# A change to a kernel

A Trainium2 kernel in Tile for eight cores. Each change is traced through the code before it is run; then its result is given, and at the end why.

## The reference

~~~python
import numpy as np
import jax
import jax.numpy as jnp
def _softmax(x, axis=-1):
    return jax.nn.softmax(x, axis=axis)
def _gelu(x):
    return jax.nn.gelu(x, approximate=True)
def _silu(x):
    return jax.nn.silu(x)
def _sigmoid(x):
    return jax.nn.sigmoid(x)
def _layernorm(x, axis=-1, eps=1e-5):
    m = jnp.mean(x, axis=axis, keepdims=True)
    v = jnp.var(x, axis=axis, keepdims=True)
    return (x - m) / jnp.sqrt(v + eps)
def _scatter_add(tgt, idx, src, axis=0):
    return tgt.at[idx].add(src)
def _segment_sum(src, seg, n):
    return jax.ops.segment_sum(src, seg, n)
kernel_name = 'mk_adj_resnorm_d2_adj_512_899bd4'
def setup_float32(seed: int = 0):
    np.random.seed(seed)
    _w = jnp.asarray
    def _rec_inputs():
        import jax
        import jax.numpy as jnp
        _gk = jax.random.key(0)
        x = -0.0003929 + 0.9999 * jax.random.normal(jax.random.fold_in(_gk, 1), (32, 512, 512), jnp.float32)
        _a = jax.random.bernoulli(jax.random.fold_in(_gk, 2), 0.03125, (512, 512))
        _a = jnp.logical_or(_a, jnp.eye(512, dtype=bool))
        _af = _a.astype(jnp.float32)
        _af = _af * jax.random.uniform(jax.random.fold_in(_gk, 3), (512, 512), jnp.float32, 0.05, 1)
        adj = _af
        return x, adj
    x, adj = _rec_inputs()
    def _L0_gnn_setup():
        import jax, jax.numpy as jnp
        import numpy as np
        B, N, D, O = (8, 4096, 512, 512)
        key = jax.random.key(0)
        k1, k2, k3, k4 = jax.random.split(key, 4)
        x = jax.random.normal(k1, (B, N, D), dtype=jnp.float32)
        adj = jax.random.uniform(k2, (N, N), dtype=jnp.float32)
        weight = jax.random.normal(k3, (D, O), dtype=jnp.float32) * 0.02
        bias = jax.random.normal(k4, (O,), dtype=jnp.float32) * 0.02
        return {'x': x, 'adj': adj, 'weight': weight, 'bias': bias}
    _L0_gnn_all = _L0_gnn_setup()
    _L0_gnn_in = {k: v for k, v in _L0_gnn_all.items() if k in ('weight', 'bias', )}
    del _L0_gnn_all
    def _L1_gnn_setup():
        import jax, jax.numpy as jnp
        import numpy as np
        B, N, D, H = (16, 1025, 512, 8)
        LN_EPS = 1e-05
        def _make_mask(key, n):
            n_proto = n - 1
            adj = jax.random.bernoulli(key, 0.03, (n_proto, n_proto)).astype(jnp.float32)
            adj = jnp.clip(adj + adj.T + jnp.eye(n_proto, dtype=jnp.float32), 0.0, 1.0)
            mask = jnp.zeros((n, n), dtype=jnp.float32)
            mask = mask.at[0, :].set(1.0).at[:, 0].set(1.0)
            mask = mask.at[1:, 1:].set(adj)
            return mask
        key = jax.random.key(0)
        ks = jax.random.split(key, 7)
        s = 1.0 / np.sqrt(D)
        return {'x': jax.random.normal(ks[0], (B, N, D), dtype=jnp.float32), 'w_qkv': jax.random.uniform(ks[1], (D, 3 * D), dtype=jnp.float32, minval=-s, maxval=s), 'w_proj': jax.random.uniform(ks[2], (D, D), dtype=jnp.float32, minval=-s, maxval=s), 'b_proj': jnp.zeros((D,), dtype=jnp.float32), 'ln_gamma': jnp.ones((D,), dtype=jnp.float32), 'ln_beta': jnp.zeros((D,), dtype=jnp.float32), 'attn_mask': _make_mask(ks[3], N)}
    _L1_gnn_all = _L1_gnn_setup()
    _L1_gnn_in = {k: v for k, v in _L1_gnn_all.items() if k in ('w_qkv', 'w_proj', 'b_proj', 'ln_gamma', 'ln_beta', )}
    del _L1_gnn_all
    return {
        "x": x,
        "adj": adj,
        "L0_gnn_weight": _L0_gnn_in["weight"],
        "L0_gnn_bias": _L0_gnn_in["bias"],
        "L1_gnn_w_qkv": _L1_gnn_in["w_qkv"],
        "L1_gnn_w_proj": _L1_gnn_in["w_proj"],
        "L1_gnn_b_proj": _L1_gnn_in["b_proj"],
        "L1_gnn_ln_gamma": _L1_gnn_in["ln_gamma"],
        "L1_gnn_ln_beta": _L1_gnn_in["ln_beta"],
    }
def reference_float32(x, adj, L0_gnn_weight, L0_gnn_bias, L1_gnn_w_qkv, L1_gnn_w_proj, L1_gnn_b_proj, L1_gnn_ln_gamma, L1_gnn_ln_beta):
    import jax
    import jax.numpy as jnp
    def _L0_gnn_ref(x, adj, weight, bias):
        import jax, jax.numpy as jnp
        import numpy as np
        B, N, D, O = (8, 4096, 512, 512)
        y = jnp.einsum('nm,bmd->bnd', adj, x)
        out = jnp.einsum('bnd,do->bno', y, weight) + bias
        return out
    def _L1_gnn_ref(x, w_qkv, w_proj, b_proj, ln_gamma, ln_beta, attn_mask):
        import jax, jax.numpy as jnp
        import numpy as np
        B, N, D, H = (16, 1025, 512, 8)
        LN_EPS = 1e-05
        def _make_mask(key, n):
            n_proto = n - 1
            adj = jax.random.bernoulli(key, 0.03, (n_proto, n_proto)).astype(jnp.float32)
            adj = jnp.clip(adj + adj.T + jnp.eye(n_proto, dtype=jnp.float32), 0.0, 1.0)
            mask = jnp.zeros((n, n), dtype=jnp.float32)
            mask = mask.at[0, :].set(1.0).at[:, 0].set(1.0)
            mask = mask.at[1:, 1:].set(adj)
            return mask
        b, n, d = x.shape
        hd = d // H
        scale = hd ** (-0.5)
        qkv = (x @ w_qkv).reshape(b, n, 3, H, hd).transpose(2, 0, 3, 1, 4)
        q, k, v = (qkv[0], qkv[1], qkv[2])
        attn = jnp.einsum('bhnd,bhmd->bhnm', q, k) * scale
        attn = jnp.where(attn_mask[None, None] == 0, -jnp.inf, attn)
        attn = jax.nn.softmax(attn, axis=-1)
        o = jnp.einsum('bhnm,bhmd->bhnd', attn, v).transpose(0, 2, 1, 3).reshape(b, n, d)
        o = o @ w_proj + b_proj
        mu = jnp.mean(o, axis=-1, keepdims=True)
        var = jnp.mean(jnp.square(o - mu), axis=-1, keepdims=True)
        ln = (o - mu) * jax.lax.rsqrt(var + LN_EPS) * ln_gamma + ln_beta
        return o + ln
    x = _layernorm(x + _L0_gnn_ref(x, adj, L0_gnn_weight, L0_gnn_bias), axis=-1)
    x = _layernorm(x + _L1_gnn_ref(x, L1_gnn_w_qkv, L1_gnn_w_proj, L1_gnn_b_proj, L1_gnn_ln_gamma, L1_gnn_ln_beta, adj), axis=-1)
    return x
_drawn_inputs = setup_float32
def setup_float32(seed=0):
    import zlib
    import numpy as np
    out = dict(_drawn_inputs(seed))
    spreads = {'L1_gnn_b_proj': (0.0, 0.1), 'L1_gnn_ln_gamma': (1.0, 0.2), 'L1_gnn_ln_beta': (0.0, 0.1)}
    factors = {}
    for name, (base, spread) in spreads.items():
        noise = np.random.default_rng([zlib.crc32(name.encode()), seed]).standard_normal(out[name].shape)
        drawn = base * np.exp(spread * noise) if base else spread * noise
        out[name] = jnp.asarray(drawn.astype(out[name].dtype))
    for name, factor in factors.items():
        out[name] = (out[name] * factor).astype(out[name].dtype)
    return out
def setup_inputs():
    return {k: jnp.asarray(v).astype(jnp.bfloat16) for k, v in setup_float32(0).items()}
def reference(**inputs):
    out = reference_float32(**{k: v.astype(jnp.float32) for k, v in inputs.items()})
    return jax.tree.map(lambda v: v.astype(jnp.bfloat16), out)
~~~

## The kernel

This version passes the check below.

~~~python
import concourse.bass as bass
from concourse import mybir
from concourse.masks import make_identity
BF = mybir.dt.bfloat16
F32 = mybir.dt.float32
AF = mybir.ActivationFunctionType
OP = mybir.AluOpType
P = 128
D = 512
NT = 4
NB = 4
H = 8
HD = 64
EPS = 1e-5
def input_shard_spec():
    return {"x": (("core_a", "core_b", "hbm"), None, None)}
def kernel(tc, ins, outs):
    nc = tc.nc
    x, adj = ins["x"], ins["adj"]
    out = outs[0]
    PS = bass.MemoryType.PSUM
    from contextlib import ExitStack
    with ExitStack() as es:
        const = es.enter_context(tc.tile_pool(name="const", bufs=1))
        work = es.enter_context(tc.tile_pool(name="work", bufs=2))
        prob = es.enter_context(tc.tile_pool(name="prob", bufs=3))
        small = es.enter_context(tc.tile_pool(name="small", bufs=4))
        recvp = es.enter_context(tc.tile_pool(name="recv", bufs=1))
        work1 = es.enter_context(tc.tile_pool(name="work1", bufs=1))
        ps_s = es.enter_context(tc.tile_pool(name="ps_s", bufs=2, space=PS))
        ps_o = es.enter_context(tc.tile_pool(name="ps_o", bufs=1, space=PS))
        ps_g = es.enter_context(tc.tile_pool(name="ps_g", bufs=2, space=PS))
        ident = const.tile([P, P], BF, name="ident")
        make_identity(nc, ident[:])
        adj_sb = const.tile([P, NT, D], BF, name="adj_sb")
        nc.sync.dma_start(out=adj_sb[:], in_=adj[:, :].rearrange("(t p) m -> p t m", p=P))
        xs = []
        for b in range(NB):
            xt = const.tile([P, NT, D], BF, name=f"x{b}")
            (nc.scalar if b == 0 else nc.sync).dma_start(
                out=xt[:], in_=x[b, :, :].rearrange("(t p) d -> p t d", p=P))
            xs.append(xt)
            if b == 0:
                w0 = const.tile([P, NT, D], BF, name="w0")
                nc.scalar.dma_start(out=w0[:], in_=ins["L0_gnn_weight"][:, :].rearrange("(t p) o -> p t o", p=P))
                wq = const.tile([P, NT, 3 * D], BF, name="wq")
                nc.scalar.dma_start(out=wq[:], in_=ins["L1_gnn_w_qkv"][:, :].rearrange("(t p) o -> p t o", p=P))
                b0 = const.tile([P, D], BF, name="b0")
                nc.sync.dma_start(out=b0[:], in_=ins["L0_gnn_bias"][:].partition_broadcast(P))
        wp = const.tile([P, NT, D], BF, name="wp")
        nc.sync.dma_start(out=wp[:], in_=ins["L1_gnn_w_proj"][:, :].rearrange("(t p) o -> p t o", p=P))
        bp = const.tile([1, D], BF, name="bp")
        nc.sync.dma_start(out=bp[:], in_=ins["L1_gnn_b_proj"][:].unsqueeze(0))
        gam = const.tile([P, D], BF, name="gam")
        nc.sync.dma_start(out=gam[:], in_=ins["L1_gnn_ln_gamma"][:].partition_broadcast(P))
        bet = const.tile([P, D], BF, name="bet")
        nc.sync.dma_start(out=bet[:], in_=ins["L1_gnn_ln_beta"][:].partition_broadcast(P))
        ones_row = const.tile([1, P], BF, name="ones_row")
        nc.vector.memset(ones_row[:], 1.0)
        mhalf = const.tile([P, NT], F32, name="mhalf")
        nc.vector.memset(mhalf[:], -0.5)
        adjT = const.tile([P, NT, D], BF, name="adjT")
        maskT = const.tile([P, NT, D], BF, name="maskT")
        for m in range(NT):
            pt = ps_g.tile([P, NT, P], BF, name="pt", tag="g")
            for n in range(NT):
                nc.tensor.transpose(pt[:, n, :], adj_sb[:, n, m * P:(m + 1) * P], ident[:])
            nc.vector.tensor_copy(adjT[:, m, :], pt[:].rearrange("p n q -> p (n q)"))
            nc.vector.tensor_scalar(maskT[:, m, :], adjT[:, m, :], 0.0, None, OP.not_equal)
        wpc = const.tile([P, NT, D], BF, name="wpc")
        for t in range(NT):
            st = small.tile([P, 6], F32, name="wst")
            nc.vector.bn_stats(st[:], wp[:, t, :])
            mv = small.tile([P, 2], F32, name="wmv")
            nc.vector.bn_aggr(mv[:], st[:])
            nc.vector.tensor_scalar(wpc[:, t, :], wp[:, t, :], mv[:, 0:1], None, OP.subtract)
        bst = small.tile([1, 6], F32, name="bst")
        nc.vector.bn_stats(bst[:], bp[:])
        bmv = small.tile([1, 2], F32, name="bmv")
        nc.vector.bn_aggr(bmv[:], bst[:])
        bpc = const.tile([1, D], BF, name="bpc")
        nc.vector.tensor_scalar(bpc[:], bp[:], bmv[:, 0:1], None, OP.subtract)
        V = [const.tile([P, NT, H, HD + 1], BF, name=f"V{i}") for i in range(2)]
        for i in range(2):
            nc.gpsimd.memset(V[i][:, :, :, HD:HD + 1], 1.0)
        def rstd_of(var, n, name):
            r = small.tile([P, n], F32, name=name)
            nc.gpsimd.tensor_scalar(r[:], var, EPS, None, OP.add)
            nc.gpsimd.tensor_tensor(r[:], r[:], mhalf[:, :n], OP.pow)
            return r
        for b in range(NB):
            xt = xs[b]
            yT = work.tile([P, NT, D], BF, name="yT")
            for d in range(NT):
                pg = ps_g.tile([P, D], F32, name="pg", tag="g")
                for m in range(NT):
                    nc.tensor.matmul(pg[:], xt[:, m, d * P:(d + 1) * P], adjT[:, m, :],
                                     start=(m == 0), stop=(m == NT - 1))
                nc.scalar.copy(yT[:, d, :], pg[:])
            xb = work1.tile([P, NT, D], BF, name="xb")
            x1 = work.tile([P, NT, D], BF, name="x1")
            pre = work.tile([P, NT, D], BF, name="pre")
            mv1 = small.tile([P, NT, 2], F32, name="mv1")
            for n in range(NT):
                nc.gpsimd.tensor_tensor(xb[:, n, :], xt[:, n, :], b0[:], OP.add)
                pg = ps_g.tile([P, D], F32, name="pg", tag="g")
                for d in range(NT):
                    nc.tensor.matmul(pg[:], yT[:, d, n * P:(n + 1) * P], w0[:, d, :],
                                     start=(d == 0), stop=(d == NT - 1))
                nc.vector.tensor_tensor(pre[:, n, :], pg[:], xb[:, n, :], OP.add)
                st = small.tile([P, 6], F32, name="st1")
                nc.vector.bn_stats(st[:], pre[:, n, :])
                nc.vector.bn_aggr(mv1[:, n, :], st[:])
            r1 = rstd_of(mv1[:, :, 1], NT, "r1")
            x1T = work.tile([P, NT, D], BF, name="x1T")
            x1b = work.tile([P, NT, D], BF, name="x1b")
            for n in range(NT):
                nc.gpsimd.tensor_scalar(x1[:, n, :], pre[:, n, :], mv1[:, n, 0:1], r1[:, n:n + 1],
                                        OP.subtract, OP.mult)
                nc.gpsimd.tensor_tensor(x1b[:, n, :], x1[:, n, :], bet[:], OP.add)
            for d in range(NT):
                pt = ps_g.tile([P, NT, P], BF, name="pt", tag="g")
                for n in range(NT):
                    nc.tensor.transpose(pt[:, n, :], x1[:, n, d * P:(d + 1) * P], ident[:])
                nc.vector.tensor_copy(x1T[:, d, :], pt[:].rearrange("p n q -> p (n q)"))
            qT = work.tile([P, NT, D], BF, name="qT")
            kT = work.tile([P, NT, D], BF, name="kT")
            v = V[b % 2]
            for j in range(NT):
                for dst, off, eng in ((qT, 0, 0), (kT, D, 1)):
                    pg = ps_g.tile([P, D], F32, name="pg", tag="g")
                    for d in range(NT):
                        nc.tensor.matmul(pg[:], wq[:, d, off + j * P: off + (j + 1) * P], x1T[:, d, :],
                                         start=(d == 0), stop=(d == NT - 1))
                    if eng == 0:
                        nc.scalar.copy(dst[:, j, :], pg[:])
                    else:
                        nc.vector.tensor_copy(dst[:, j, :], pg[:])
            for n in range(NT):
                pg = ps_g.tile([P, D], F32, name="pg", tag="g")
                for d in range(NT):
                    nc.tensor.matmul(pg[:], x1T[:, d, n * P:(n + 1) * P], wq[:, d, 2 * D:3 * D],
                                     start=(d == 0), stop=(d == NT - 1))
                nc.scalar.copy(v[:, n, :, 0:HD], pg[:].rearrange("p (h e) -> p h e", h=H))
            O = work1.tile([P, NT, H, HD], BF, name="O")
            for j in range(NT):
                pr = prob.tile([P, NT, 2, D], BF, name="pr")
                for k in range(NT):
                    ps = ps_s.tile([P, 2, D], F32, name="ps")
                    for e in range(2):
                        nc.tensor.matmul(ps[:, e, :], kT[e * HD:(e + 1) * HD, j, k * P:(k + 1) * P],
                                         qT[e * HD:(e + 1) * HD, j, :], start=True, stop=True)
                    nc.scalar.activation(pr[:, k, :, :], ps[:], AF.Exp, scale=HD ** -0.5)
                    nc.vector.tensor_tensor(
                        pr[:, k, :, :], pr[:, k, :, :],
                        maskT[:, k, :].unsqueeze(1).to_broadcast([P, 2, D]), OP.mult)
                po = ps_o.tile([P, 2, D], F32, name="po")
                pov = po[:, :, 0:NT * (HD + 1)].rearrange("p e (q c) -> p e q c", q=NT)
                for e in range(2):
                    for q in range(NT):
                        for k in range(NT):
                            nc.tensor.matmul(pov[:, e, q, :], pr[:, k, e, q * P:(q + 1) * P],
                                             v[:, k, 2 * j + e, :], start=(k == 0), stop=(k == NT - 1))
                rd = small.tile([P, 2, NT], F32, name="rd")
                nc.vector.reciprocal(rd[:], pov[:, :, :, HD])
                nc.vector.tensor_tensor(
                    O[:, :, 2 * j:2 * j + 2, :].rearrange("p q e c -> p e q c"),
                    pov[:, :, :, 0:HD],
                    rd[:].unsqueeze(3).to_broadcast([P, 2, NT, HD]), OP.mult)
            OT = work1.tile([P, NT, D], BF, name="OT")
            for j in range(NT):
                pt = ps_g.tile([P, NT, P], BF, name="pt", tag="g")
                for q in range(NT):
                    nc.tensor.transpose(pt[:, q, :], O[:, q, 2 * j:2 * j + 2, :].rearrange("p e c -> p (e c)"), ident[:])
                nc.vector.tensor_copy(OT[:, j, :], pt[:].rearrange("p n q -> p (n q)"))
            z = work1.tile([P, NT, D], BF, name="z")
            res = work.tile([P, NT, D], BF, name="res")
            mv2 = small.tile([P, NT, 2], F32, name="mv2")
            for q in range(NT):
                pg = ps_g.tile([P, D], F32, name="pg", tag="g")
                for j in range(NT):
                    nc.tensor.matmul(pg[:], OT[:, j, q * P:(q + 1) * P], wpc[:, j, :],
                                     start=(j == 0), stop=False)
                nc.tensor.matmul(pg[:], ones_row[:], bpc[:], start=False, stop=True)
                st = small.tile([P, 6], F32, name="st2")
                nc.vector.bn_stats(st[:], pg[:])
                mva = small.tile([P, 2], F32, name="mva")
                nc.vector.bn_aggr(mva[:], st[:])
                ra = rstd_of(mva[:, 1:2], 1, "ra")
                p1 = work.tile([P, D], BF, name="p1")
                nc.vector.tensor_tensor(p1[:], pg[:], gam[:], OP.mult)
                p2 = work.tile([P, D], BF, name="p2")
                nc.vector.scalar_tensor_tensor(p2[:], p1[:], ra[:, 0:1], pg[:], OP.mult, OP.add)
                nc.gpsimd.tensor_tensor(z[:, q, :], p2[:], x1b[:, q, :], OP.add)
                st = small.tile([P, 6], F32, name="st3")
                nc.vector.bn_stats(st[:], z[:, q, :])
                nc.vector.bn_aggr(mv2[:, q, :], st[:])
            r2 = rstd_of(mv2[:, :, 1], NT, "r2")
            for q in range(NT):
                nc.gpsimd.tensor_scalar(res[:, q, :], z[:, q, :], mv2[:, q, 0:1], r2[:, q:q + 1],
                                        OP.subtract, OP.mult)
            every = recvp.tile([P, 8, NT * D], BF, name="every")
            with tc.collective(replica_groups=[list(range(8))], shared_outs=[every[:]], sems=1) as cc:
                (recv,) = cc.sems
                inc = cc.remote_dma_broadcast_einops(every[:], res[:].rearrange("p t d -> p (t d)"),
                                                     remote_sem=recv, repeat="R p f -> S p R f")
                cc.wait_inc(recv, inc, acquire=[every[:]])
            ov = out[:, :, :].rearrange("(r b) (t p) d -> b p r t d", b=NB, p=P)
            for r in range(8):
                nc.sync.dma_start(out=ov[b, :, r], in_=every[:, r, :].rearrange("p (t d) -> p t d", t=NT))
~~~

## The check

Each version is built for the chip and then run in the instruction-level simulator with its race detector on. The run must end, and the outputs must be finite and agree with the reference within bounds. A version can fail by a data race, a semaphore race, a deadlock, NaN or inf, wrong values, a read of memory that it has not written, or a refusal by the build. The simulator fills memory that was never written with NaN and refuses most reads of bytes that still belong to an earlier tile. Tile gives a tile its slot at its first write; tiles of one tag take their slots in the order in which the code first writes them, while other ready work may be reordered; a deadlock over slots is found when the kernel is built.

## Change 1, to the kernel above

~~~diff
--- before.py
+++ after.py
@@ -1,3 +1,4 @@
+from contextlib import ExitStack
 import concourse.bass as bass
 from concourse import mybir
 from concourse.masks import make_identity
@@ -5,6 +6,7 @@
 F32 = mybir.dt.float32
 AF = mybir.ActivationFunctionType
 OP = mybir.AluOpType
+ET = mybir.EngineType
 P = 128
 D = 512
 NT = 4
@@ -19,14 +21,14 @@
     x, adj = ins["x"], ins["adj"]
     out = outs[0]
     PS = bass.MemoryType.PSUM
-    from contextlib import ExitStack
     with ExitStack() as es:
         const = es.enter_context(tc.tile_pool(name="const", bufs=1))
         work = es.enter_context(tc.tile_pool(name="work", bufs=2))
+        work1 = es.enter_context(tc.tile_pool(name="work1", bufs=1))
+        work3 = es.enter_context(tc.tile_pool(name="work3", bufs=3))
         prob = es.enter_context(tc.tile_pool(name="prob", bufs=3))
-        small = es.enter_context(tc.tile_pool(name="small", bufs=4))
+        small = es.enter_context(tc.tile_pool(name="small", bufs=6))
         recvp = es.enter_context(tc.tile_pool(name="recv", bufs=1))
-        work1 = es.enter_context(tc.tile_pool(name="work1", bufs=1))
         ps_s = es.enter_context(tc.tile_pool(name="ps_s", bufs=2, space=PS))
         ps_o = es.enter_context(tc.tile_pool(name="ps_o", bufs=1, space=PS))
         ps_g = es.enter_context(tc.tile_pool(name="ps_g", bufs=2, space=PS))
@@ -55,10 +57,14 @@
         nc.sync.dma_start(out=gam[:], in_=ins["L1_gnn_ln_gamma"][:].partition_broadcast(P))
         bet = const.tile([P, D], BF, name="bet")
         nc.sync.dma_start(out=bet[:], in_=ins["L1_gnn_ln_beta"][:].partition_broadcast(P))
+        es.enter_context(tc.manual_schedule(engines={ET.PE, ET.Activation, ET.DVE, ET.Pool}))
         ones_row = const.tile([1, P], BF, name="ones_row")
         nc.vector.memset(ones_row[:], 1.0)
         mhalf = const.tile([P, NT], F32, name="mhalf")
         nc.vector.memset(mhalf[:], -0.5)
+        V = [const.tile([P, NT, H, HD + 1], BF, name=f"V{i}") for i in range(2)]
+        for i in range(2):
+            nc.gpsimd.memset(V[i][:, :, :, HD:HD + 1], 1.0)
         adjT = const.tile([P, NT, D], BF, name="adjT")
         maskT = const.tile([P, NT, D], BF, name="maskT")
         for m in range(NT):
@@ -66,145 +72,210 @@
             for n in range(NT):
                 nc.tensor.transpose(pt[:, n, :], adj_sb[:, n, m * P:(m + 1) * P], ident[:])
             nc.vector.tensor_copy(adjT[:, m, :], pt[:].rearrange("p n q -> p (n q)"))
-            nc.vector.tensor_scalar(maskT[:, m, :], adjT[:, m, :], 0.0, None, OP.not_equal)
         wpc = const.tile([P, NT, D], BF, name="wpc")
-        for t in range(NT):
-            st = small.tile([P, 6], F32, name="wst")
-            nc.vector.bn_stats(st[:], wp[:, t, :])
-            mv = small.tile([P, 2], F32, name="wmv")
-            nc.vector.bn_aggr(mv[:], st[:])
-            nc.vector.tensor_scalar(wpc[:, t, :], wp[:, t, :], mv[:, 0:1], None, OP.subtract)
-        bst = small.tile([1, 6], F32, name="bst")
-        nc.vector.bn_stats(bst[:], bp[:])
-        bmv = small.tile([1, 2], F32, name="bmv")
-        nc.vector.bn_aggr(bmv[:], bst[:])
         bpc = const.tile([1, D], BF, name="bpc")
-        nc.vector.tensor_scalar(bpc[:], bp[:], bmv[:, 0:1], None, OP.subtract)
-        V = [const.tile([P, NT, H, HD + 1], BF, name=f"V{i}") for i in range(2)]
-        for i in range(2):
-            nc.gpsimd.memset(V[i][:, :, :, HD:HD + 1], 1.0)
-        def rstd_of(var, n, name):
-            r = small.tile([P, n], F32, name=name)
+        def late_setup():
+            for m in range(NT):
+                nc.vector.tensor_scalar(maskT[:, m, :], adjT[:, m, :], 0.0, None, OP.not_equal)
+        def centre_proj():
+            for t in range(NT):
+                st = small.tile([P, 6], F32, name="wst")
+                nc.vector.bn_stats(st[:], wp[:, t, :])
+                mv = small.tile([P, 2], F32, name="wmv")
+                nc.vector.bn_aggr(mv[:], st[:])
+                nc.vector.tensor_scalar(wpc[:, t, :], wp[:, t, :], mv[:, 0:1], None, OP.subtract)
+            bst = small.tile([1, 6], F32, name="bst")
+            nc.vector.bn_stats(bst[:], bp[:])
+            bmv = small.tile([1, 2], F32, name="bmv")
+            nc.vector.bn_aggr(bmv[:], bst[:])
+            nc.vector.tensor_scalar(bpc[:], bp[:], bmv[:, 0:1], None, OP.subtract)
+        def rstd_of(var, name):
+            r = small.tile([P, 1], F32, name=name)
             nc.gpsimd.tensor_scalar(r[:], var, EPS, None, OP.add)
-            nc.gpsimd.tensor_tensor(r[:], r[:], mhalf[:, :n], OP.pow)
+            nc.gpsimd.tensor_tensor(r[:], r[:], mhalf[:, :1], OP.pow)
             return r
-        for b in range(NB):
+        T = {}
+        def pre_units(b):
             xt = xs[b]
-            yT = work.tile([P, NT, D], BF, name="yT")
-            for d in range(NT):
+            yT = work1.tile([P, NT, D], BF, name="yT")
+            x1 = work1.tile([P, NT, D], BF, name="x1")
+            x1T = work1.tile([P, NT, D], BF, name="x1T")
+            x1b = work3.tile([P, NT, D], BF, name="x1b")
+            qT = work.tile([P, NT, D], BF, name="qT")
+            kT = work.tile([P, NT, D], BF, name="kT")
+            v = V[b % 2]
+            T[b] = dict(x1b=x1b, qT=qT, kT=kT, v=v)
+            xb = work1.tile([P, NT, D], BF, name="xb")
+            def u_y(d):
                 pg = ps_g.tile([P, D], F32, name="pg", tag="g")
                 for m in range(NT):
                     nc.tensor.matmul(pg[:], xt[:, m, d * P:(d + 1) * P], adjT[:, m, :],
                                      start=(m == 0), stop=(m == NT - 1))
                 nc.scalar.copy(yT[:, d, :], pg[:])
-            xb = work1.tile([P, NT, D], BF, name="xb")
-            x1 = work.tile([P, NT, D], BF, name="x1")
-            pre = work.tile([P, NT, D], BF, name="pre")
-            mv1 = small.tile([P, NT, 2], F32, name="mv1")
-            for n in range(NT):
-                nc.gpsimd.tensor_tensor(xb[:, n, :], xt[:, n, :], b0[:], OP.add)
+                nc.gpsimd.tensor_tensor(xb[:, d, :], xt[:, d, :], b0[:], OP.add)
+            def u_w(n):
                 pg = ps_g.tile([P, D], F32, name="pg", tag="g")
                 for d in range(NT):
                     nc.tensor.matmul(pg[:], yT[:, d, n * P:(n + 1) * P], w0[:, d, :],
                                      start=(d == 0), stop=(d == NT - 1))
-                nc.vector.tensor_tensor(pre[:, n, :], pg[:], xb[:, n, :], OP.add)
+                pre = work.tile([P, D], BF, name="pre")
+                nc.vector.tensor_tensor(pre[:], pg[:], xb[:, n, :], OP.add)
                 st = small.tile([P, 6], F32, name="st1")
-                nc.vector.bn_stats(st[:], pre[:, n, :])
-                nc.vector.bn_aggr(mv1[:, n, :], st[:])
-            r1 = rstd_of(mv1[:, :, 1], NT, "r1")
-            x1T = work.tile([P, NT, D], BF, name="x1T")
-            x1b = work.tile([P, NT, D], BF, name="x1b")
-            for n in range(NT):
-                nc.gpsimd.tensor_scalar(x1[:, n, :], pre[:, n, :], mv1[:, n, 0:1], r1[:, n:n + 1],
-                                        OP.subtract, OP.mult)
+                nc.vector.bn_stats(st[:], pre[:])
+                mv1 = small.tile([P, 2], F32, name="mv1")
+                nc.vector.bn_aggr(mv1[:], st[:])
+                r1 = rstd_of(mv1[:, 1:2], "r1")
+                nc.vector.tensor_scalar(x1[:, n, :], pre[:], mv1[:, 0:1], r1[:, 0:1], OP.subtract, OP.mult)
                 nc.gpsimd.tensor_tensor(x1b[:, n, :], x1[:, n, :], bet[:], OP.add)
-            for d in range(NT):
+            def u_t(n):
                 pt = ps_g.tile([P, NT, P], BF, name="pt", tag="g")
-                for n in range(NT):
-                    nc.tensor.transpose(pt[:, n, :], x1[:, n, d * P:(d + 1) * P], ident[:])
-                nc.vector.tensor_copy(x1T[:, d, :], pt[:].rearrange("p n q -> p (n q)"))
-            qT = work.tile([P, NT, D], BF, name="qT")
-            kT = work.tile([P, NT, D], BF, name="kT")
-            v = V[b % 2]
-            for j in range(NT):
-                for dst, off, eng in ((qT, 0, 0), (kT, D, 1)):
-                    pg = ps_g.tile([P, D], F32, name="pg", tag="g")
-                    for d in range(NT):
-                        nc.tensor.matmul(pg[:], wq[:, d, off + j * P: off + (j + 1) * P], x1T[:, d, :],
-                                         start=(d == 0), stop=(d == NT - 1))
-                    if eng == 0:
-                        nc.scalar.copy(dst[:, j, :], pg[:])
-                    else:
-                        nc.vector.tensor_copy(dst[:, j, :], pg[:])
-            for n in range(NT):
+                for d in range(NT):
+                    nc.tensor.transpose(pt[:, d, :], x1[:, n, d * P:(d + 1) * P], ident[:])
+                nc.vector.tensor_copy(x1T[:, :, n * P:(n + 1) * P], pt[:])
+            def u_qk(j, which):
+                pg = ps_g.tile([P, D], F32, name="pg", tag="g")
+                off = which * D + j * P
+                for d in range(NT):
+                    nc.tensor.matmul(pg[:], wq[:, d, off: off + P], x1T[:, d, :],
+                                     start=(d == 0), stop=(d == NT - 1))
+                nc.scalar.copy((kT if which else qT)[:, j, :], pg[:])
+            def u_v(n):
                 pg = ps_g.tile([P, D], F32, name="pg", tag="g")
                 for d in range(NT):
                     nc.tensor.matmul(pg[:], x1T[:, d, n * P:(n + 1) * P], wq[:, d, 2 * D:3 * D],
                                      start=(d == 0), stop=(d == NT - 1))
                 nc.scalar.copy(v[:, n, :, 0:HD], pg[:].rearrange("p (h e) -> p h e", h=H))
-            O = work1.tile([P, NT, H, HD], BF, name="O")
-            for j in range(NT):
-                pr = prob.tile([P, NT, 2, D], BF, name="pr")
+            a = [lambda d=d: u_y(d) for d in range(NT)] + [lambda n=n: u_w(n) for n in range(NT)]
+            c = [lambda n=n: u_t(n) for n in range(NT)]
+            c += [lambda: u_qk(0, 0), lambda: u_qk(0, 1), lambda: u_qk(1, 0), lambda: u_qk(1, 1)]
+            c += [lambda n=n: u_v(n) for n in range(NT)]
+            c += [lambda: u_qk(2, 0), lambda: u_qk(2, 1), lambda: u_qk(3, 0), lambda: u_qk(3, 1)]
+            return a, c
+        def post_units(b):
+            OT = work1.tile([P, NT, D], BF, name="OT")
+            res = work.tile([P, NT, D], BF, name="res")
+            def u_ot(q):
+                O = T[b]["O"]
+                pt = ps_g.tile([P, NT, P], BF, name="pt", tag="g")
+                for j in range(NT):
+                    nc.tensor.transpose(pt[:, j, :], O[:, q, 2 * j:2 * j + 2, :].rearrange("p e c -> p (e c)"),
+                                        ident[:])
+                nc.vector.tensor_copy(OT[:, :, q * P:(q + 1) * P], pt[:])
+            def u_pr(q):
+                x1b = T[b]["x1b"]
+                pg = ps_g.tile([P, D], F32, name="pg", tag="g")
+                for j in range(NT):
+                    nc.tensor.matmul(pg[:], OT[:, j, q * P:(q + 1) * P], wpc[:, j, :],
+                                     start=(j == 0), stop=False)
+                nc.tensor.matmul(pg[:], ones_row[:], bpc[:], start=False, stop=True)
+                junk = work.tile([P, D], BF, name="junk")
+                ssq = small.tile([P, 1], F32, name="ssq")
+                nc.scalar.activation(junk[:], pg[:], AF.Square, scale=D ** -0.5, accum_out=ssq[:])
+                ra = rstd_of(ssq[:], "ra")
+                w = work.tile([P, D], BF, name="w")
+                nc.gpsimd.tensor_scalar(w[:], gam[:], ra[:, 0:1], 1.0, OP.mult, OP.add)
+                p1 = work.tile([P, D], BF, name="p1")
+                nc.vector.tensor_tensor(p1[:], pg[:], w[:], OP.mult)
+                z = work.tile([P, D], BF, name="z")
+                nc.gpsimd.tensor_tensor(z[:], p1[:], x1b[:, q, :], OP.add)
+                st = small.tile([P, 6], F32, name="st3")
+                nc.vector.bn_stats(st[:], z[:])
+                mv2 = small.tile([P, 2], F32, name="mv2")
+                nc.vector.bn_aggr(mv2[:], st[:])
+                r2 = rstd_of(mv2[:, 1:2], "r2")
+                nc.vector.tensor_scalar(res[:, q, :], z[:], mv2[:, 0:1], r2[:, 0:1], OP.subtract, OP.mult)
+            def gather():
+                every = recvp.tile([P, 8, NT * D], BF, name="every")
+                with tc.collective(replica_groups=[list(range(8))], shared_outs=[every[:]], sems=1) as cc:
+                    (recv,) = cc.sems
+                    inc = cc.remote_dma_broadcast_einops(every[:], res[:].rearrange("p t d -> p (t d)"),
+                                                         remote_sem=recv, repeat="R p f -> S p R f")
+                    cc.wait_inc(recv, inc, acquire=[every[:]])
+                ov = out[:, :, :].rearrange("(r b) (t p) d -> b p r t d", b=NB, p=P)
+                for r in range(8):
+                    nc.sync.dma_start(out=ov[b, :, r], in_=every[:, r, :].rearrange("p (t d) -> p t d", t=NT))
+            return [lambda: u_ot(0), lambda: u_ot(1), lambda: u_pr(0), lambda: u_ot(2), lambda: u_pr(1),
+                    lambda: u_ot(3), lambda: u_pr(2), lambda: (u_pr(3), gather())]
+        S = {}
+        PR = {}
+        PO = {}
+        G = NB * 16
+        def s_mm(g):
+            b, s = divmod(g, 16)
+            j, k = divmod(s, 4)
+            qT, kT = T[b]["qT"], T[b]["kT"]
+            ps = ps_s.tile([P, 2, D], F32, name="ps")
+            for e in range(2):
+                nc.tensor.matmul(ps[:, e, :], kT[e * HD:(e + 1) * HD, j, k * P:(k + 1) * P],
+                                 qT[e * HD:(e + 1) * HD, j, :], start=True, stop=True)
+            S[g] = ps
+        def s_exp(g):
+            j4, k = divmod(g, 4)
+            if k == 0:
+                PR[j4] = prob.tile([P, NT, 2, D], BF, name="pr")
+            pr = PR[j4]
+            nc.scalar.activation(pr[:, k, :, :], S.pop(g)[:], AF.Exp, scale=HD ** -0.5)
+            if k % 2 == 1:
+                nc.vector.tensor_tensor(
+                    pr[:, k - 1:k + 1, :, :], pr[:, k - 1:k + 1, :, :],
+                    maskT[:, k - 1:k + 1, :].unsqueeze(2).to_broadcast([P, 2, 2, D]), OP.mult)
+        def pv(g):
+            j4, q = divmod(g - 5, 4)
+            if j4 < 0 or j4 >= NB * 4:
+                return
+            b, j = divmod(j4, 4)
+            v = T[b]["v"]
+            pr = PR[j4]
+            if q == 0:
+                PO[j4] = ps_o.tile([P, 2, D], F32, name="po")
+            pov = PO[j4][:, :, 0:NT * (HD + 1)].rearrange("p e (q c) -> p e q c", q=NT)
+            for e in range(2):
                 for k in range(NT):
-                    ps = ps_s.tile([P, 2, D], F32, name="ps")
-                    for e in range(2):
-                        nc.tensor.matmul(ps[:, e, :], kT[e * HD:(e + 1) * HD, j, k * P:(k + 1) * P],
-                                         qT[e * HD:(e + 1) * HD, j, :], start=True, stop=True)
-                    nc.scalar.activation(pr[:, k, :, :], ps[:], AF.Exp, scale=HD ** -0.5)
-                    nc.vector.tensor_tensor(
-                        pr[:, k, :, :], pr[:, k, :, :],
-                        maskT[:, k, :].unsqueeze(1).to_broadcast([P, 2, D]), OP.mult)
-                po = ps_o.tile([P, 2, D], F32, name="po")
-                pov = po[:, :, 0:NT * (HD + 1)].rearrange("p e (q c) -> p e q c", q=NT)
-                for e in range(2):
-                    for q in range(NT):
-                        for k in range(NT):
-                            nc.tensor.matmul(pov[:, e, q, :], pr[:, k, e, q * P:(q + 1) * P],
-                                             v[:, k, 2 * j + e, :], start=(k == 0), stop=(k == NT - 1))
+                    nc.tensor.matmul(pov[:, e, q, :], pr[:, k, e, q * P:(q + 1) * P],
+                                     v[:, k, 2 * j + e, :], start=(k == 0), stop=(k == NT - 1))
+            if q == NT - 1:
+                if j == 0:
+                    T[b]["O"] = work.tile([P, NT, H, HD], BF, name="O")
+                O = T[b]["O"]
                 rd = small.tile([P, 2, NT], F32, name="rd")
                 nc.vector.reciprocal(rd[:], pov[:, :, :, HD])
                 nc.vector.tensor_tensor(
                     O[:, :, 2 * j:2 * j + 2, :].rearrange("p q e c -> p e q c"),
                     pov[:, :, :, 0:HD],
                     rd[:].unsqueeze(3).to_broadcast([P, 2, NT, HD]), OP.mult)
-            OT = work1.tile([P, NT, D], BF, name="OT")
-            for j in range(NT):
-                pt = ps_g.tile([P, NT, P], BF, name="pt", tag="g")
-                for q in range(NT):
-                    nc.tensor.transpose(pt[:, q, :], O[:, q, 2 * j:2 * j + 2, :].rearrange("p e c -> p (e c)"), ident[:])
-                nc.vector.tensor_copy(OT[:, j, :], pt[:].rearrange("p n q -> p (n q)"))
-            z = work1.tile([P, NT, D], BF, name="z")
-            res = work.tile([P, NT, D], BF, name="res")
-            mv2 = small.tile([P, NT, 2], F32, name="mv2")
-            for q in range(NT):
-                pg = ps_g.tile([P, D], F32, name="pg", tag="g")
-                for j in range(NT):
-                    nc.tensor.matmul(pg[:], OT[:, j, q * P:(q + 1) * P], wpc[:, j, :],
-                                     start=(j == 0), stop=False)
-                nc.tensor.matmul(pg[:], ones_row[:], bpc[:], start=False, stop=True)
-                st = small.tile([P, 6], F32, name="st2")
-                nc.vector.bn_stats(st[:], pg[:])
-                mva = small.tile([P, 2], F32, name="mva")
-                nc.vector.bn_aggr(mva[:], st[:])
-                ra = rstd_of(mva[:, 1:2], 1, "ra")
-                p1 = work.tile([P, D], BF, name="p1")
-                nc.vector.tensor_tensor(p1[:], pg[:], gam[:], OP.mult)
-                p2 = work.tile([P, D], BF, name="p2")
-                nc.vector.scalar_tensor_tensor(p2[:], p1[:], ra[:, 0:1], pg[:], OP.mult, OP.add)
-                nc.gpsimd.tensor_tensor(z[:, q, :], p2[:], x1b[:, q, :], OP.add)
-                st = small.tile([P, 6], F32, name="st3")
-                nc.vector.bn_stats(st[:], z[:, q, :])
-                nc.vector.bn_aggr(mv2[:, q, :], st[:])
-            r2 = rstd_of(mv2[:, :, 1], NT, "r2")
-            for q in range(NT):
-                nc.gpsimd.tensor_scalar(res[:, q, :], z[:, q, :], mv2[:, q, 0:1], r2[:, q:q + 1],
-                                        OP.subtract, OP.mult)
-            every = recvp.tile([P, 8, NT * D], BF, name="every")
-            with tc.collective(replica_groups=[list(range(8))], shared_outs=[every[:]], sems=1) as cc:
-                (recv,) = cc.sems
-                inc = cc.remote_dma_broadcast_einops(every[:], res[:].rearrange("p t d -> p (t d)"),
-                                                     remote_sem=recv, repeat="R p f -> S p R f")
-                cc.wait_inc(recv, inc, acquire=[every[:]])
-            ov = out[:, :, :].rearrange("(r b) (t p) d -> b p r t d", b=NB, p=P)
-            for r in range(8):
-                nc.sync.dma_start(out=ov[b, :, r], in_=every[:, r, :].rearrange("p (t d) -> p t d", t=NT))
+        a0, c0 = pre_units(0)
+        for u in a0:
+            u()
+        late_setup()
+        for u in c0[:8]:
+            u()
+        carry = c0[8:]
+        s_mm(0)
+        for b in range(NB):
+            fill = list(carry)
+            carry = []
+            if b == 0:
+                fill.append(centre_proj)
+            a, c = pre_units(b + 1) if b + 1 < NB else ([], [])
+            fill += a
+            if b > 0:
+                fill += post_units(b - 1)
+            fill += c
+            n = len(fill)
+            done = 0
+            for s in range(16):
+                g = 16 * b + s
+                if s < 15:
+                    s_mm(g + 1)
+                s_exp(g)
+                tgt = (n * (s + 1) + 15) // 16
+                while done < tgt:
+                    fill[done]()
+                    done += 1
+                pv(g)
+            if b + 1 < NB:
+                s_mm(16 * (b + 1))
+        for g in range(G, G + 5):
+            pv(g)
+        for u in post_units(NB - 1):
+            u()
~~~

### Trace

1. The diff, in order.
- Imports: `ExitStack` moves to the top and `ET` is new.
- Pools: `work1` moves, `work3` (3 bufs) is new, `small` goes from 4 to 6.
- `manual_schedule` is entered for PE, Activation, DVE and Pool.
- The `V` memsets move earlier. `maskT` goes into `late_setup`, and `wpc`/`bpc` into `centre_proj`.
- `rstd_of` becomes one column wide.
- `pre_units` holds `u_y`, `u_w`, `u_t`, `u_qk`, `u_v`. `yT`, `x1`, `x1T` go to one buffer, `x1b` to three, and `pre` becomes one row block.
- `post_units` holds `u_ot`, `u_pr`, `gather`. The projection variance now comes from `AF.Square` with `accum_out`.
- `s_mm`, `s_exp` and `pv` split attention into steps g, with `pv` lagging by 5. `O` moves to `work` (2 bufs).
- The driver interleaves `fill` with 16 steps per batch.

2. Space. Could the new pools overflow SBUF? Bytes per partition:
- const 67216.
- work 2*(4*4096+5*1024)=43008.
- work1 5*4096=20480.
- work3 12288.
- prob 24576.
- every 32768.

The sum is 200336. `small`, 13 tags times 6 slots at 32 bytes, adds about 2.5 KB, giving roughly 203 KB. The Trainium skill's SBUF page gives about 208 KiB usable (212992), so it fits by more than 9 KB. PSUM is 2*2 banks for `ps`, 2 for `po` and 2 for tag "g", eight in all.

3. Prologue. `a0` runs 4 `u_y` then 4 `u_w`, then `late_setup` writes `maskT`, then `c0[:8]` runs 4 `u_t`, q/k for j=0 and q/k for j=1. `carry` holds 4 `u_v` and q/k for j=2 and 3. `s_mm(0)` reads `kT[:, 0]` and `qT[:, 0]`, both written. `u_t(n)` puts x1 chunk d into `pt[:, d, :]` and copies to `x1T[:, :, n*P:(n+1)*P]`, which is the right transpose. The lambdas bind `d=d` and `n=n`.

4. Block 0. `fill` has 8+1+8+16=33 entries, and `tgt = (33*(s+1)+15)//16` gives 3, 5, 7, 9, 11 for s=0..4. The `u_v` of batch 0 (indices 0..3) are issued by s=1. `pv` first works at g=5, so V0 is written by then. q/k for j=2 (indices 4, 5) are issued by s=2, and `s_mm(8)` comes at s=7. `centre_proj` is index 8, at s=3, long before any `u_pr`. At s=15 tgt is 33, so nothing is dropped.

5. Slots under a fixed order. Can a first write precede the last access of the tile it replaces?
- `ps`: `s_mm(g+1)` is written before `s_exp(g)`, with `s_exp(g-1)` already issued. Two buffers suffice.
- `po`: q=0 of the next head pair follows the DVE reads at q=3.
- `pr`: tile j4 is first written at g=4*j4, and tile j4-3 is last read at g=4*(j4-3)+3+5=4*j4-4, earlier.
- `x1b`: batches b-1, b and b+1 are live, three slots.
- `qT`/`kT`: batches b and b+1, two slots.
- `x1T`: `u_t` of b+1 follows the last `u_qk` of b, in block 0 since the carry stands first in `fill`, later since each block issues its whole `fill` before the next block.

No cycle over slots appears among the printed lines.

6. V sharing. `u_v` of batch b+1 overwrites `V[(b+1) % 2]`, the tile of batch b-1. In block 1 `u_v` is at indices 24..27, s=12 and 13, while `pv` of batch b-1 ends at s=4. That order holds.

7. Operands. `pr[:, k-1:k+1, :, :]` is [P,2,2,D], and so is the broadcast mask. On Pool, `w` is gam*ra+1 from SBUF only; `p1` reads one PSUM tensor on DVE. The Square scale D**-0.5 makes `ssq` a mean square of centred rows, which is the variance. `p1` = pg*(1+gam*ra), the same expression as before.

8. `O` against `u_ot`. Is every head of `O` written before `u_ot` reads it? `u_ot(q)` transposes `O[:, q, 2 * j:2 * j + 2, :]` for j=0..3, heads 0..7. `O` is written only under `if q == NT - 1` in `pv(g)`, where `j4, q = divmod(g - 5, 4)`. For batch 0:
- j=0: g-5=3, g=8.
- j=1: g=12.
- j=2: g=16.
- j=3: g-5=15, g=20, which is block 1, s=4.

9. When `u_ot(0)` of batch 0 is issued. In block 1 the carry is empty, `a` has 8, `post_units(0)` has 8 and `c` has 16, so n=32. `tgt = (32*(s+1)+15)//16 = 2*(s+1)`: 2, 4, 6, 8, 10 for s=0..4. After s=3, done=8. At s=4 the loop runs `fill[8]` and `fill[9]`, that is `u_ot(0)` and `u_ot(1)`. The body order is `s_mm(g + 1)`, `s_exp(g)`, the `while done < tgt` loop, then `pv(g)`. So both transposing units stand in the code before `pv(20)`.

10. What those transposes read. `T[0]["O"]` exists since g=8, so the lookup succeeds. Heads 0..5 are written at g=8, 12 and 16. Heads 6 and 7, `O[:, 0, 6:8, :]` and `O[:, 1, 6:8, :]`, have no earlier write. Could tracking order the later write first? Dependencies follow the order of the code, so `pv(20)`'s DVE write becomes a write after the read, and PE keeps its listed order under `manual_schedule`. The bytes are the first slot of tag `O` in its own pool space, used by nothing before, hence never written and filled with NaN.

11. Other blocks. Block 2 has the same count and the same one-step miss, on slot 1, also never used. In block 3 `a` and `c` are empty, n=8, tgt=(8*(s+1)+15)//16=1 at s=0, so `u_ot(0)` of batch 2 is issued before `pv(48)` writes j=2 and long before j=3. There the slot formerly held batch 0's `O`. Only the final `post_units(NB - 1)`, after the loop over G..G+4, finds its `O` complete.

12. Weighing. The `O` fault is fixed by counts and by code order, and met in every schedule, first at block 1, s=4. The transpose reads never-written SBUF. If the simulator lets that read through, NaN travels through `OT`, the projection and `z` into the output, so E is the near alternative label. No build refusal or slot cycle was found ahead of it. The internals of `manual_schedule` and the collective's engines are not printed. The forecast is a failure by a read of unwritten memory.

Verdict before the run: it reads memory that it has not written, or goes out of bounds (chance of passing: 4 in 100).

### Result

The version produced NaN or inf.

~~~text
concourse.bass_interp.WorkerFailure: Worker process crashed during simulation: 1 (exit code 1), 2 (exit code 1), 3 (exit code 1), 4 (exit code 1), 5 (exit code 1), 6 (exit code 1), 7 (exit code 1), 8 (exit code 1)
Worker 1 raised bass_rust.NonfiniteError: pt_948 has 16384 nan elements, 25%
(The other workers' errors are in this exception's `raised`, and on stderr.)
~~~

## Trying a fix

Steps 8 to 10 found it: `pt_948` in worker 1's line likely is `u_ot(0)`'s `pt`, whose 65536 elements hold one unwritten quarter, the `j=3` chunk of 16384 (25%). Step 11's block 3 needs its units delayed; blocks 1 and 2 need `pv(g)` ahead of them.

~~~diff
--- before.py
+++ after.py
@@ -257,5 +257,5 @@
             if b == 0:
                 fill.append(centre_proj)
-            a, c = pre_units(b + 1) if b + 1 < NB else ([], [])
+            a, c = pre_units(b + 1) if b + 1 < NB else ([lambda: None] * 8, [])
             fill += a
             if b > 0:
@@ -269,9 +269,9 @@
                     s_mm(g + 1)
                 s_exp(g)
+                pv(g)
                 tgt = (n * (s + 1) + 15) // 16
                 while done < tgt:
                     fill[done]()
                     done += 1
-                pv(g)
             if b + 1 < NB:
                 s_mm(16 * (b + 1))
~~~

In blocks 1 and 2 `u_ot(0)` now follows `pv` at s=4, the last write of `O`. In block 3 eight empty units give n=16, so it comes at s=8. `pv` still follows `u_v` and both mask writes of its `pr`; no tile is added, and `O` keeps two live batches. The remaining risk is a fault in `manual_schedule` or the collective that the NaN hid. Chance of passing: 86 in 100.

The patched version passed the check.

The run confirms the order: with `pv(g)` ahead of the units and eight empty units in block 3, the check passes; the patched version was not run on a chip. Neither hunk was run alone. "need `pv(g)` ahead of them" is too strong: later units would also do. Eight is more than needed: three give n=11 and `u_ot(0)` at s=4, after `pv`. Block 3 gives up its overlap before s=8.

## Why change 1 failed

The rule (code, message): a tile's bytes must be written earlier in the code than their reader, because a read traced before its write is ordered before it. In the first kernel the whole j loop filled `O` before the `OT` loop. A chip is harmed: it would transpose leftover bytes for heads 6 and 7, and in block 3 batch 2's early units read heads not yet written for that batch. Not run.

The trace in hindsight. Steps 8 to 10 decided it and hold: g=20 for heads 6 and 7 against tgt 10 at s=4 recount exactly. Step 12 and the verdict found the fault but forecast the wrong class of failure, since the version failed by NaN and not by a refused read of unwritten memory. The result settles step 12's doubt over how the read would show: it surfaced already in `pt`, before `OT` or the output. It also shows that the build went through, as steps 2, 5 and 7 expected. Step 11's later cases, in blocks 2 and 3, recount correctly, but the failing run did not show them. The patched version has neither: in block 2 `u_ot(0)` follows `pv` within s=4, and in block 3 it comes at s=8. Step 10 rested in part on `manual_schedule` keeping the listed order, whose body is not printed; both results agree.

To carry over. When a loop is turned into interleaved units with a lagging stage, compute for every block, the last one with its shorter list included, the step at which each consumer unit is issued and the step at which its last producer writes, and compare them in code order within the same step.
